# A change to a kernel

A Trainium2 kernel in raw Bass. Each change is traced through the code before it is run; then its result is given, and at the end why.

## The kernel

This version passes the check below. Parts that the changes do not touch are left out, as marked.

~~~python
from contextlib import ExitStack
import numpy as np
import concourse.bass as bass
from concourse import mybir
F32 = mybir.dt.float32
F32R = mybir.dt.float32r
BF16 = mybir.dt.bfloat16
F16 = mybir.dt.float16
FP8 = mybir.dt.float8e4
U32 = mybir.dt.uint32
I32 = mybir.dt.int32
ALU = mybir.AluOpType
ACT = mybir.ActivationFunctionType
AX = mybir.AxisListType
D = 128
TILES = 32
N = TILES * D
CH = 512
CHUNKS = N // CH
TPC = CH // D
# ... lines 21 to 25 left out
HD = D // HEADS
# ... lines 27 to 33 left out
        self.sem, self.base, self.per, self.slots = sem, base, per, slots
        self.credit = per * slots
    def done(self, i):
        return i * self.per + (self.base + self.per * (1 + self.slots))
# ... lines 38 to 41 left out
        self.sem, self.count = sem, 0
# ... lines 43 to 46 left out
class Core:
# ... lines 48 to 50 left out
    def sb(self, name, shape, dt=F32, ctx=None):
        return (ctx or self.ctx).enter_context(self.nc.sbuf_tensor(name, shape, dt))
    def ps(self, name, ctx, shape=(128, CH), dt=F32):
        return ctx.enter_context(self.nc.psum_tensor(name, list(shape), dt))
    def counter(self, name, items, per=1, slots=2):
        if name not in self.counters:
            self.counters[name] = [self.ctx.enter_context(self.nc.semaphore(f"s_{name}")), 0]
        sem, base = self.counters[name]
        self.counters[name][1] += (items + slots) * per
        return Counter(sem, base, per, slots)
# ... lines 61 to 70 left out
def spread(ap, n):
    return ap.unsqueeze(2).to_broadcast([ap.shape[0], ap.shape[1], n])
# ... lines 73 to 78 left out
        ps = [k.ps(f"ps_logit{u}", here) for u in range(2)]
        loaded = k.counter("loaded", 4, 16)
        arrived = [k.counter(f"arrived{u}", PAIRS, 16) for u in range(2)]
        high = k.counter("high", CHUNKS)
        low = k.counter("low", CHUNKS)
        scored = k.counter("scored", CHUNKS)
        kept = k.counter("kept", CHUNKS)
# ... lines 86 to 166 left out
def norm_phase(k, name, add_y=False, routed=0, add_xn=False, router=None, quant=None, rows=False, columns=True):
    nc = k.nc
    turns = bool(columns or router or quant)
    with ExitStack() as here:
# ... lines 171 to 197 left out
        high = k.counter("high", CHUNKS * bool(columns or quant))
        low = k.counter("low", CHUNKS * bool(columns or quant))
        scored = k.counter("scored", CHUNKS * bool(router or quant))
        kept = k.counter("kept", CHUNKS * bool(router or quant))
# ... lines 202 to 204 left out
        link = k.chain("dve_steps")
# ... lines 206 to 334 left out
        def _(dve):
# ... lines 336 to 390 left out
            def split(w):
# ... lines 392 to 408 left out
                if router:
                    for u, c in chunks:
# ... lines 411 to 414 left out
                        else:
                            dve.tensor_tensor(out.rearrange("p (t e) -> p t e", e=E),
                                                       psl[u][:, :TPC * E].rearrange("p (t e) -> p t e", e=E),
                                                       br[:].unsqueeze(1).to_broadcast([128, TPC, E]), ALU.add) \
                                                           .then_inc(kept.sem, 1)
# ... lines 420 to 424 left out
def finish_phase(k, out, routed):
    nc = k.nc
    with ExitStack() as here:
# ... lines 428 to 438 left out
        def _(sp):
# ... lines 440 to 443 left out
            for c in range(CHUNKS):
# ... lines 445 to 447 left out
                sp.dma_start(out[:, cols(c)], k.X[:, cols(c)]).then_inc(stored.sem, 16)
            sp.wait_ge(stored.sem, stored.done(CHUNKS - 1))
NBLOCKS = 96
# ... lines 451 to 453 left out
BLANK = 9 * CH
# ... lines 455 to 461 stand in the diff
            pool.indirect_dma_start(k.in_rows[:], bass.IndirectOffsetOnAxis(ap=k.sent_to[:, j, i:i + 1], axis=0),
                                    rows[:, i], None).then_inc(sem, 16)
def route_phase(k, name, E, top, logits, rule, blocks, size=CH, bias=None, cap=None):
    nc = k.nc
# ... lines 466 to 476 stand in the diff
        before = k.sb(f"{name}_before", [128, 128], BF16, here)
        ones = k.sb(f"{name}_ones", [128, 128], BF16, here)
        bits = k.sb(f"{name}_bits", [128, W * L // TILES], BF16, here)
        chain_mask = k.sb(f"{name}_chain", [128, E * L], F32, here)
# ... lines 481 to 499 stand in the diff
        shifted = k.counter("shifted", curves)
        curved = k.counter("curved", curves)
        const = k.chain("constants")
        link = k.chain("dve_steps")
# ... lines 504 to 509 stand in the diff
        def by_expert(ap):
            return ap.rearrange("p (t e) -> p e t", e=E)
        if bias is not None:
# ... lines 513 to 516 left out
                sp.wait_ge(loaded.sem, loaded.done(0))
# ... lines 518 to 534 stand in the diff
                const(pool, pool.iota(first_row[:], [[cap, E]], base=0, channel_multiplier=0,
                                      allow_small_or_imprecise_dtypes=True))
                const(pool, pool.iota(spare[:].rearrange("p j t -> p (j t)"), [[128, top * TILES]], base=E * cap,
                                      channel_multiplier=1, allow_small_or_imprecise_dtypes=True))
            pool.nop().then_inc(ready.sem, 1)
        @block.scalar
        def _(act):
            act.nop().then_inc(curved.sem, curved.credit)
            act.wait_ge(shifted.sem, shifted.done(0))
            if rule == "sigmoid":
                act.activation(val[:], logits[:], ACT.Sigmoid)
# ... lines 546 to 552 stand in the diff
        @block.tensor
        def _(pe):
# ... lines 555 to 558 left out
            for b in range(banks):
                lo, hi = b * per, min(E, b * per + per)
                if cap is not None:
                    chosen = bits[:].rearrange("p (j t e) -> p e j t", j=top, e=E)[:, lo:hi]
                else:
                    chosen = by_expert(bits[:])[:, lo:hi]
# ... lines 565 to 570 stand in the diff
                dve.nop().then_inc(s.sem, s.credit)
            if bias is not None:
                dve.wait_ge(loaded.sem, loaded.done(0))
            if rule == "sigmoid":
                dve.tensor_tensor(v3(eq[:]), v3(logits[:]),
# ... lines 576 to 592 stand in the diff
                link(dve, dve.tensor_tensor(v3(eq[:]), v3(eq[:]), rev[:].unsqueeze(1).to_broadcast([128, TILES, E]),
# ... lines 594 to 600 stand in the diff
                dve.tensor_copy(bits[:], picks[:].rearrange("p j w -> p (j w)")).then_inc(masks_ready.sem, 1)
            else:
                for j in range(2, top):
                    src = picks[:, 0] if j == 2 else eq[:]
                    link(dve, dve.tensor_tensor(eq[:], src, picks[:, j], ALU.add))
                src = picks[:, 0] if top == 2 else eq[:]
                dve.tensor_tensor(bits[:], src, picks[:, 1], ALU.add).then_inc(masks_ready.sem, 1)
            if rule == "sigmoid":
                dve.wait_ge(masks_ready.sem, masks_ready.done(0))
# ... lines 610 to 616 stand in the diff
                                  ALU.subtract).then_inc(shifted.sem, 1)
                dve.wait_ge(curved.sem, curved.done(1 if last else 0))
            link(dve, dve.tensor_reduce(red[:], tops[:].rearrange("p j t -> p t j"), AX.X, ALU.add))
            link(dve, dve.tensor_scalar(red[:], red[:], 1e-12, None, ALU.max))
            link(dve, dve.reciprocal(red[:], red[:]))
# ... lines 622 to 624 left out
            for b in range(banks):
                part = slice(b * CH, min(E * L, b * CH + CH))
# ... lines 627 to 633 left out
            if cap is None:
                more = over[:, :E * PARTS].rearrange("p (e s) -> p e s", s=PARTS)
# ... lines 636 to 651 left out
            for j in range(top):
                if cap is not None:
                    mine = row[:].rearrange("p (e j t) -> p j t e", j=top, t=TILES)[:, j]
                    link(dve, dve.tensor_tensor(v3(eq[:]), v3(picks[:, j]), valid[:, j], ALU.mult))
                    link(dve, dve.tensor_reduce(ok[:, j], v3(eq[:]), AX.X, ALU.add))
                else:
                    mine = row[:].rearrange("p (e t) -> p t e", t=TILES)
                link(dve, dve.tensor_tensor(v3(eq[:]), v3(picks[:, j]), mine, ALU.mult))
                link(dve, dve.tensor_reduce(at[:, j], v3(eq[:]), AX.X, ALU.add))
            if cap is not None:
                link(dve, dve.tensor_tensor(k.gates[:, :top], k.gates[:, :top], ok[:], ALU.mult))
                link(dve, dve.tensor_tensor(at[:], at[:], spare[:], ALU.subtract))
                link(dve, dve.tensor_tensor(at[:], at[:], ok[:], ALU.mult))
# ... lines 665 to 682 stand in the diff
    WC = 2 * FT * D
    UP = FT * D
    HB = 2 * CH
    func = {"relu": ACT.Relu, "gelu": ACT.Gelu}[kind]
    pre = CHUNKS * shared
    steps = pre + blocks
    outs = (CHUNKS if shared else 0) + blocks
    loads = shared + blocks // max(fixed, 1)
    zb = outs - blocks
    RAW = 3
    ROWS_IN = 4
    with ExitStack() as here:
        raw = k.sb(f"{name}_raw", [128, RAW, WC], F32, here)
        wh = k.sb(f"{name}_wh", [128, 2, WC], F32R, here)
        wl = k.sb(f"{name}_wl", [128, 2, WC], F32R, here)
# ... lines 698 to 701 left out
        hh = k.sb(f"{name}_hh", [128, 2, 2 * HB], F32R, here)
# ... lines 703 to 710 stand in the diff
        psu = [k.ps(f"{name}_psu{u}", here, (128, HB)) for u in range(2)]
        psy = [k.ps(f"{name}_psy{u}", here) for u in range(2)]
        psz = k.ps(f"{name}_psz", here)
        per = 16 * (3 if bias else 1)
        sent = k.counter("rows_sent", TILES * top, 16, slots=0)
        w_in = [k.counter(f"w_in{v}", -(-(loads - v) // RAW), per, slots=1) for v in range(RAW)]
        x_in = [k.counter(f"x_in{v}", -(-(blocks - v) // ROWS_IN), 16, slots=1) for v in range(ROWS_IN)]
        y_out = [k.counter(f"y_out{v}", -(-(blocks - v) // 2), 16 * TPC, slots=0) for v in range(2)]
        placed = k.counter("rows_placed", blocks, slots=0)
        link = k.chain("dve_steps")
# ... lines 721 to 727 stand in the diff
        xsplit = k.counter("x_split", blocks, slots=1)
        first = k.counter("first_product", 2 * steps)
        acted = k.counter("acted", 2 * steps)
        hsplit = k.counter("h_split", 2 * steps)
        second = k.counter("second_product", steps)
# ... lines 733 to 736 left out
        def load_of(t):
            return t % shared if t < pre else shared + (t - pre) // max(fixed, 1)
        def last_use(n):
            if n < shared:
                return pre - shared + n
            return pre + (n - shared + 1) * max(fixed, 1) - 1
# ... lines 743 to 753 left out
        def _(sp):
            for s in w_in + x_in:
                sp.nop().then_inc(s.sem, s.credit)
            def fetch_weights(n):
                v = n % RAW
                there = w_in[v]
                if n >= RAW:
                    sp.wait_ge(down_low.sem, down_low.done(n - RAW))
                if n >= 4 and bias:
                    sp.wait_ge(evac.sem, evac.done(out_of(last_use(n - 4))))
# ... lines 764 to 769 left out
                sp.dma_start(raw[:, v], w_dram[:, bass.ds(e * WC, WC)]).then_inc(there.sem, 16)
                if bias:
                    sp.dma_start(b1[:, n % 4], bias[0][:, bass.ds(e * FT, FT)]).then_inc(there.sem, 16)
                    sp.dma_start(b2[:, n % 4], bias[1][:, bass.ds(e, 1)],
                                 allow_slow_non_contiguous=True).then_inc(there.sem, 16)
            def fetch_rows(b):
                there = x_in[b % ROWS_IN]
                if b >= ROWS_IN:
                    sp.wait_ge(turned.sem, turned.done(b - ROWS_IN))
                    sp.wait_ge(placed.sem, placed.done(b - ROWS_IN))
# ... lines 780 to 783 left out
            sp.wait_ge(sent.sem, sent.done(TILES * top - 1))
            for b in range(ROWS_IN):
                fetch_rows(b)
            for b in range(blocks):
                n = shared + RAW + b // max(fixed, 1)
                if n < loads and b % max(fixed, 1) == 0:
# ... lines 790 to 792 left out
        @block.gpsimd
# ... lines 794 to 829 stand in the diff
        @block.tensor
        def _(pe):
            for s in (turned, first, second, zturned):
# ... lines 833 to 839 left out
            def up(t):
# ... lines 841 to 848 left out
                pe.wait_ge(up_low.sem, up_low.done(load_of(t)))
                for p in range(2):
# ... lines 851 to 854 left out
                    last.then_inc(first.sem, 1)
            def down(t):
                v, o = load_of(t) % 2, out_of(t)
                opens = t >= pre or t % shared == 0
                pe.wait_ge(down_low.sem, down_low.done(load_of(t)))
# ... lines 860 to 893 left out
        def _(act):
            for s in (xhigh, acted):
                act.nop().then_inc(s.sem, s.credit)
            def high(n, part):
                there = w_in[n % RAW]
                act.wait_ge(there.sem, there.done(n // RAW))
                act.activation(wh[:, n % 2, part], raw[:, n % RAW, part], ACT.Copy).then_inc(shared_high.sem, 1)
# ... lines 901 to 917 left out
            def keep_rows(o):
# ... lines 919 to 922 left out
                if b >= 2:
                    act.wait_ge(y_out[b % 2].sem, y_out[b % 2].done(b // 2 - 1))
# ... lines 925 to 944 left out
        def _(dve):
            for s in (up_low, down_low, xsplit, hsplit, evac, zout):
                dve.nop().then_inc(s.sem, s.credit)
            def low(n, part, there, i, kept):
                dve.wait_ge(there.sem, there.done(i))
                dve.tensor_tensor(wl[:, n % 2, part], raw[:, n % RAW, part], wh[:, n % 2, part].bitcast(F32),
                                  ALU.subtract).then_inc(kept.sem, 1)
            def low_up(t):
# ... lines 953 to 992 stand in the diff
                dve.wait_ge(zturned.sem, zturned.free(o))
# ... lines 994 to 997 left out
            def add_shared(o):
# ... lines 999 to 1001 left out
                dve.tensor_tensor(k.X[:, cols(o)], k.X[:, cols(o)], psz[:], ALU.add).then_inc(zout.sem, 1)
            for n in range(shared):
                low(n, slice(0, UP), shared_high, 2 * n, up_low)
                low(n, slice(UP, WC), shared_high, 2 * n + 1, down_low)
            def one(lo, hi):
                blocks_too = lo >= pre
# ... lines 1008 to 1022 stand in the diff
                        evacuate(out_of(t - 1))
                    if blocks_too and t + 2 < hi:
                        low_up(t + 2)
# ... lines 1026 to 1036 stand in the diff
                add_shared(out_of(hi - 1))
            sweeps(one)
def glu_phase(k, name, E, top, blocks, w_dram, shared):
    nc = k.nc
    WC = 3 * D
    UP = 2 * D
    SLOTS = 6
    pre = CHUNKS * shared
    steps = pre + blocks
    loads = shared + blocks
    AHEAD = 2
    ROWS_IN = 4
    B = 256
    TPB = B // D
    OUT = 4
    with ExitStack() as here:
        raw = k.sb(f"{name}_raw", [128, SLOTS, WC], F32, here)
        wh = k.sb(f"{name}_wh", [128, SLOTS, WC], F32R, here)
        wl = k.sb(f"{name}_wl", [128, SLOTS, WC], F32R, here)
        xr = k.select[:, :2 * ROWS_IN * TPB * DW].bitcast(F32).rearrange("p (s t d) -> p s t d", s=ROWS_IN, d=DW)
        xh = k.sb(f"{name}_xh", [128, 2, B], F32R, here)
        xl = k.sb(f"{name}_xl", [128, 2, B], F32R, here)
        gate = k.sb(f"{name}_gate", [128, 2, CH], F32, here)
        hf = k.sb(f"{name}_hf", [128, 2, CH], F32, here)
        hh = k.sb(f"{name}_hh", [128, 4, CH], F32R, here)
# ... lines 1062 to 1071 stand in the diff
        psz = k.ps(f"{name}_psz", here)
        sent = k.counter("rows_sent", TILES * top, 16, slots=0)
        w_in = [k.counter(f"w_in{v}", -(-(loads - v) // SLOTS), 16, slots=1) for v in range(SLOTS)]
# ... lines 1075 to 1081 stand in the diff
        turned = k.counter("x_turned", blocks)
        xhigh = k.counter("x_high", blocks)
        xsplit = k.counter("x_split", blocks, slots=1)
        first = k.counter("first_product", steps)
# ... lines 1086 to 1089 left out
        second = k.counter("second_product", steps, slots=4)
# ... lines 1091 to 1094 left out
        def load_of(t):
            return t % shared if t < pre else shared + t - pre
        def last_use(n):
            return pre - shared + n if n < shared else pre + n - shared
# ... lines 1099 to 1110 left out
        def _(sp):
            for s in w_in + x_in:
                sp.nop().then_inc(s.sem, s.credit)
            def fetch_weights(n):
# ... lines 1115 to 1122 left out
                sp.dma_start(raw[:, v], w_dram[:, bass.ds(e * WC, WC)]).then_inc(there.sem, 16)
            def fetch_rows(b):
                there = x_in[b % ROWS_IN]
                if b >= ROWS_IN:
                    sp.wait_ge(turned.sem, turned.done(b - ROWS_IN))
                    sp.wait_ge(placed.sem, placed.done(b - ROWS_IN))
# ... lines 1129 to 1132 left out
            sp.wait_ge(sent.sem, sent.done(TILES * top - 1))
            for b in range(AHEAD + ROWS_IN):
                fetch_rows(b)
            for b in range(blocks):
                if shared + SLOTS + b < loads:
                    fetch_weights(shared + SLOTS + b)
                if b + AHEAD + ROWS_IN < blocks:
                    fetch_rows(b + AHEAD + ROWS_IN)
# ... lines 1141 to 1155 stand in the diff
            for v in range(OUT):
                pool.wait_ge(y_out[v].sem, y_out[v].done((blocks - 1 - v) // OUT))
        @block.tensor
        def _(pe):
# ... lines 1160 to 1167 left out
            def up(t):
# ... lines 1169 to 1176 left out
                pe.wait_ge(wlow.sem, wlow.done(load_of(t)))
# ... lines 1178 to 1182 left out
                last.then_inc(first.sem, 1)
# ... lines 1184 to 1223 left out
        def _(act):
# ... lines 1225 to 1235 left out
            def high(t):
                act.wait_ge(hidden.sem, hidden.done(t))
                act.wait_ge(second.sem, second.free(t))
                act.activation(hh[:, t % 4, :width(t)], hf[:, t % 2, :width(t)], ACT.Copy).then_inc(hhigh.sem, 1)
# ... lines 1240 to 1245 left out
            def high_weights(n):
# ... lines 1247 to 1250 left out
                act.activation(wh[:, v], raw[:, v], ACT.Copy).then_inc(whigh.sem, 1)
            for n in range(SLOTS):
                high_weights(n)
            def one(lo, hi):
                blocks_too = lo >= pre
# ... lines 1256 to 1281 left out
        def _(dve):
            for s in (wlow, xsplit, hidden, hsplit, evac, zout):
                dve.nop().then_inc(s.sem, s.credit)
            def low(n):
                v = n % SLOTS
                dve.wait_ge(whigh.sem, whigh.done(n))
                dve.tensor_tensor(wl[:, v], raw[:, v], wh[:, v].bitcast(F32), ALU.subtract).then_inc(wlow.sem, 1)
# ... lines 1289 to 1317 stand in the diff
                n = width(t)
                dve.tensor_tensor(hf[:, t % 2, :n], gate[:, t % 2, :n], psu[t % 2][:, CH:CH + n], ALU.mult).then_inc(hidden.sem, 1)
            def split_h(t):
                dve.wait_ge(hhigh.sem, hhigh.done(t))
                n = width(t)
                dve.tensor_tensor(hl[:, t % 4, :n], hf[:, t % 2, :n], hh[:, t % 4, :n].bitcast(F32), ALU.subtract) \
                    .then_inc(hsplit.sem, 1)
            def evacuate(t):
                o = out_of(t)
                dve.wait_ge(second.sem, second.done(t))
                dve.wait_ge(zturned.sem, zturned.free(o))
                dve.tensor_copy(ys[:, o % 2], psy[o % 2][:]).then_inc(evac.sem, 1)
# ... lines 1330 to 1336 stand in the diff
                blocks_too = lo >= pre
                if blocks_too:
                    for n in range(3):
                        low(shared + n)
# ... lines 1341 to 1371 stand in the diff
                    evacuate(hi - 1)
                    add_shared(out_of(hi - 1))
            sweeps(one)
def attention_phase(k, name, kind, w_q=None, w_k=None, w_v=None, w_o=None, b_q=None, b_k=None, b_v=None, b_o=None,
# ... lines 1376 to 1383 left out
    with ExitStack() as here:
# ... lines 1385 to 1399 left out
        if project:
            wraw = k.Y[:, :3 * D]
            wh = k.sb(f"{name}_wh", [D, 3 * D], F32R, here)
            wl = k.sb(f"{name}_wl", [D, 3 * D], F32R, here)
# ... lines 1404 to 1476 left out
        def _(sp):
# ... lines 1478 to 1487 left out
            with sp.Fori(0, CHUNKS // 2) as i:
                for u in range(2):
# ... lines 1490 to 1511 left out
                    for half in range(2):
# ... lines 1513 to 1518 left out
                        for piece, part in enumerate((0, 1, 0)):
                            for h in range(4):
                                row = 4 * HD * piece + HD * h
# ... lines 1522 to 1718 left out
        def _(dve):
# ... lines 1720 to 1730 left out
            def chunk_piece(i, u, q):
# ... lines 1732 to 1735 left out
                if q == 3:
                    dve.wait_ge(padded.sem, padded.free(i * (4 * BPC) + (2 * u * BPC + 7)))
                    if project:
                        dve.wait_ge(pieces.sem, pieces.done(n))
                        src = psm[:]
                    else:
                        dve.wait_ge(v_in.sem, v_in.done(c))
                        src = vtmp[:]
# ... lines 1744 to 1755 left out
                src = psm[:]
                if stable:
# ... lines 1758 to 1764 left out
                    src = ptmp
# ... lines 1766 to 1797 left out
            def normalise(i, j):
# ... lines 1799 to 1805 left out
                dve.tensor_tensor(ost[:, j % 2].rearrange("p (h d) -> p h d", d=HD), o[:, :, :HD],
                                            spread(rs[:, j % 2], HD), ALU.mult).then_inc(onorm.sem, 1)
# ... lines 1808 to 1829 left out
def network(nc, a, out):
    with ExitStack() as ctx:
        k = Core(nc, ctx)
        k.X = k.sb("X", [128, N])
        k.rows = k.sb("Y", [128, TILES, DW])
# ... lines 1835 to 1837 left out
        k.scratch = k.sb("scratch", [128, N // 2])
        k.select = k.sb("select", [128, MAXE * D], BF16)
        k.ident = k.sb("ident", [D, D])
        k.sent_to = k.sb("sent_to", [128, TOP, TILES], U32)
# ... lines 1842 to 1848 stand in the diff
        k.in_rows = nc.dram_tensor("in_rows", (IN_ROWS, DW), F32, kind="Internal").ap()
        k.out_rows = nc.dram_tensor("out_rows", (OUT_ROWS, D), F32, kind="Internal").ap()
        k.blank = k.counter("blank_rows", BLANKS, 16, slots=0)
        def logits(E):
# ... lines 1853 to 1874 left out
def _lay_out(v):
# ... lines 1876 to 1878 left out
    def first(w):
        return w.transpose(1, 0, 2)
    def second(w):
# ... lines 1882 to 1884 left out
        return np.concatenate(parts, axis=2).reshape(D, -1)
# ... lines 1886 to 1928 left out
~~~

## The check

Each version is built for the chip and then run in the instruction-level simulator with its race detector on. The run must end, and the outputs must be finite and agree with the reference within bounds. A version can fail by a data race, a semaphore race, a deadlock, NaN or inf, wrong values, a read of memory that it has not written, or a refusal by the build. The simulator fills memory that was never written with NaN and refuses most reads of bytes that still belong to an earlier tile.

## Change 1, to the kernel above

~~~diff
--- before.py
+++ after.py
@@ -455,7 +455,6 @@
 BLANKS = 7
 IN_ROWS = BLANK * BLANKS
 OUT_ROWS = TOP * N + 95 * 256
-IDX = 8
 def send_rows(k, pool, rows, count, sem):
     for i in range(TILES):
         for j in range(count):
@@ -466,11 +465,15 @@
     W = TILES * E
     L = TILES * (top if cap else 1)
     PARTS = N // size
+    sort = E > 8
+    tpb = size // D
     with ExitStack() as here:
         work = k.sb(f"{name}_work", [128, W], F32, here)
         val = k.sb(f"{name}_val", [128, W], F32, here)
         eq = k.sb(f"{name}_eq", [128, W], F32, here)
         picks = k.sb(f"{name}_picks", [128, top, W], F32, here)
+        best8 = k.sb(f"{name}_best8", [128, TILES, 8], F32, here) if sort else None
+        which8 = k.sb(f"{name}_which8", [128, TILES, 8], U32, here) if sort else None
         tops = k.sb(f"{name}_tops", [128, top, TILES], F32, here)
         rev = k.sb(f"{name}_rev", [128, E], F32, here)
         red = k.sb(f"{name}_red", [128, TILES], F32, here)
@@ -481,19 +484,24 @@
         cum = k.sb(f"{name}_cum", [128, E * L], F32, here)
         row = k.sb(f"{name}_row", [128, E * L], F32, here)
         steps = k.sb(f"{name}_steps", [128, PARTS], F32, here)
-        grid = k.sb(f"{name}_grid", [128, NBLOCKS], F32, here)
+        limit = k.sb(f"{name}_limit", [128, NBLOCKS], F32, here)
+        tab = k.sb(f"{name}_tab", [128, 2], F32, here)
+        diag = k.sb(f"{name}_diag", [128, 2, 128], F32, here)
+        full = k.sb(f"{name}_full", [128, 128], F32, here)
         first_row = k.sb(f"{name}_first", [128, E], F32, here)
         nblk = k.sb(f"{name}_nblk", [128, E], F32, here)
         upto = k.sb(f"{name}_upto", [128, E], F32, here)
         ends = k.sb(f"{name}_ends", [128, E], F32, here)
-        since = k.sb(f"{name}_since", [128, blocks * E], F32, here)
-        over = k.sb(f"{name}_over", [128, max(E * PARTS, blocks * E)], F32, here)
+        past = k.sb(f"{name}_past", [128, E], F32, here)
+        begun = k.sb(f"{name}_begun", [128, E], F32, here)
+        over = k.sb(f"{name}_over", [128, E * PARTS], F32, here)
         at = k.sb(f"{name}_at", [128, top, TILES], F32, here)
         ok = k.sb(f"{name}_ok", [128, top, TILES], F32, here)
         spare = k.sb(f"{name}_spare", [128, top, TILES], F32, here)
         banks = -(-E * L // CH)
         ps_in = [k.ps(f"{name}_ps_in{b}", here) for b in range(banks)]
         ps_all = [k.ps(f"{name}_ps_all{b}", here) for b in range(banks)]
+        ps_tab = k.ps(f"{name}_ps_tab", here)
         br = k.sb(f"{name}_br", [128, E], F32, here) if bias is not None else None
         loaded = k.counter("loaded", 1, 16) if bias is not None else None
         curves = 2 if rule == "sigmoid" else 1 if rule == "logits" else 1
@@ -504,6 +512,8 @@
         ready = k.counter("rev_ready", 1)
         masks_ready = k.counter("masks_ready", 1)
         counted = k.counter("counted", 1)
+        tabled = k.counter("tabled", 1, slots=0)
+        spread_out = k.counter("table_spread", 1, slots=0)
         block = here.enter_context(nc.Block())
         def v3(ap):
             return ap.rearrange("p (t e) -> p t e", e=E)
@@ -518,17 +528,17 @@
         @block.gpsimd
         def _(pool):
             pool.nop().then_inc(ready.sem, ready.credit)
-            const(pool, pool.iota(rev[:], [[-1, E]], base=E, channel_multiplier=0,
+            const(pool, pool.iota(rev[:], [[1, E] if sort else [-1, E]], base=0 if sort else E, channel_multiplier=0,
                                   allow_small_or_imprecise_dtypes=True))
             const(pool, pool.memset(ones[:], 1.0))
             const(pool, pool.affine_select(out=before[:], in_=ones[:], compare_op=ALU.is_gt, fill=0.0,
                                            base=0, pattern=[[1, 128]], channel_multiplier=-1))
             const(pool, pool.iota(steps[:], [[size, PARTS]], base=0, channel_multiplier=0,
                                   allow_small_or_imprecise_dtypes=True))
-            const(pool, pool.iota(grid[:], [[1, NBLOCKS]], base=0, channel_multiplier=0,
-                                  allow_small_or_imprecise_dtypes=True))
-            const(pool, pool.iota(k.rows[:, :, D], [[top * D, TILES]], base=0, channel_multiplier=top,
-                                  allow_small_or_imprecise_dtypes=True))
+            const(pool, pool.memset(full[:], 1.0))
+            const(pool, pool.iota(k.rows[:, :, D:D + top], [[top * D, TILES], [1, top]], base=0,
+                                  channel_multiplier=top, allow_small_or_imprecise_dtypes=True))
+            const(pool, pool.iota(k.ids[:, :blocks * tpb], [[D, blocks * tpb]], base=top * N, channel_multiplier=1))
             const(pool, pool.memset(chain_mask[:], 1.0))
             const(pool, pool.memset(chain_mask[:].rearrange("p (e l) -> p e l", l=L)[:, :, 0:1], 0.0))
             if cap is not None:
@@ -546,7 +556,7 @@
                 act.activation(work[:], eq[:], ACT.Sigmoid).then_inc(curved.sem, 1)
                 act.wait_ge(shifted.sem, shifted.done(1))
                 act.activation(tops[:], tops[:], ACT.Exp).then_inc(curved.sem, 1)
-            elif rule == "logits":
+            elif rule == "logits" or sort:
                 act.activation(tops[:], tops[:], ACT.Exp).then_inc(curved.sem, 1)
             else:
                 act.activation(val[:], eq[:], ACT.Exp).then_inc(curved.sem, 1)
@@ -565,6 +575,9 @@
                 pe.matmul(ps_in[b][:, :(hi - lo) * L], before[:], chosen, start=True, stop=True)
                 last = pe.matmul(ps_all[b][:, :(hi - lo) * L], ones[:], chosen, start=True, stop=True)
             last.then_inc(counted.sem, 1)
+            pe.wait_ge(tabled.sem, tabled.done(0))
+            pe.matmul(ps_tab[:, :256], full[:], diag[:].rearrange("p i b -> p (i b)"), start=True, stop=True) \
+                .then_inc(spread_out.sem, 1)
         @block.vector
         def _(dve):
             for s in (shifted, masks_ready):
@@ -576,17 +589,29 @@
                                               br[:].unsqueeze(1).to_broadcast([128, TILES, E]), ALU.add) \
                                                   .then_inc(shifted.sem, 1)
                 dve.wait_ge(curved.sem, curved.done(0))
-            elif rule == "softmax":
+            elif rule == "softmax" and not sort:
                 link(dve, dve.tensor_reduce(red[:], v3(logits[:]), AX.X, ALU.max))
                 dve.tensor_tensor(v3(eq[:]), v3(logits[:]), spread(red[:], E), ALU.subtract).then_inc(shifted.sem, 1)
                 dve.wait_ge(curved.sem, curved.done(0))
                 link(dve, dve.tensor_reduce(red[:], v3(val[:]), AX.X, ALU.add))
                 link(dve, dve.reciprocal(red[:], red[:]))
                 link(dve, dve.tensor_tensor(v3(work[:]), v3(val[:]), spread(red[:], E), ALU.mult))
-            else:
+            elif not sort:
                 link(dve, dve.tensor_copy(work[:], logits[:]))
             dve.wait_ge(ready.sem, ready.done(0))
-            for j in range(top):
+            if sort:
+                for i in range(TILES):
+                    last = dve.max(best8[:, i], v3(logits[:])[:, i])
+                link(dve, last)
+                for i in range(TILES):
+                    last = dve.max_index(which8[:, i], best8[:, i], v3(logits[:])[:, i])
+                link(dve, last)
+                link(dve, dve.tensor_copy(tops[:].rearrange("p j t -> p t j"), best8[:, :, :top]))
+                link(dve, dve.tensor_copy(k.rows[:, :, D + 4:D + 4 + top], which8[:, :, :top]))
+                for j in range(top):
+                    link(dve, dve.tensor_tensor(v3(picks[:, j]), rev[:].unsqueeze(1).to_broadcast([128, TILES, E]),
+                                                spread(k.rows[:, :, D + 4 + j], E), ALU.is_equal))
+            for j in range(0 if sort else top):
                 best = tops[:, j]
                 link(dve, dve.tensor_reduce(best, v3(work[:]), AX.X, ALU.max))
                 link(dve, dve.tensor_tensor(v3(eq[:]), v3(work[:]), spread(best, E), ALU.is_equal))
@@ -594,7 +619,7 @@
                                             ALU.mult))
                 link(dve, dve.tensor_reduce(red[:], v3(eq[:]), AX.X, ALU.max))
                 link(dve, dve.tensor_tensor(v3(picks[:, j]), v3(eq[:]), spread(red[:], E), ALU.is_equal))
-                link(dve, dve.tensor_scalar(k.rows[:, :, D + 1 + j], red[:], -1.0, float(E), ALU.mult, ALU.add))
+                link(dve, dve.tensor_scalar(k.rows[:, :, D + 4 + j], red[:], -1.0, float(E), ALU.mult, ALU.add))
                 if j + 1 < top:
                     link(dve, dve.scalar_tensor_tensor(work[:], picks[:, j], -BIG, work[:], ALU.mult, ALU.add))
             if cap is not None:
@@ -610,7 +635,7 @@
                 for j in range(top):
                     link(dve, dve.tensor_tensor(eq[:], val[:], picks[:, j], ALU.mult))
                     link(dve, dve.tensor_reduce(tops[:, j], v3(eq[:]), AX.X, ALU.add))
-            if rule != "softmax":
+            if rule != "softmax" or sort:
                 last = rule == "sigmoid"
                 link(dve, dve.tensor_reduce(red[:], tops[:].rearrange("p j t -> p t j"), AX.X, ALU.max))
                 dve.tensor_tensor(tops[:], tops[:], red[:].unsqueeze(1).to_broadcast([128, top, TILES]),
@@ -665,18 +690,23 @@
                 link(dve, dve.tensor_tensor(k.sent_to[:, :top], at[:], spare[:], ALU.add))
             else:
                 link(dve, dve.tensor_copy(k.sent_to[:, :top], at[:]))
-            past = over[:, :blocks * E].rearrange("p (b e) -> p b e", e=E)
-            begun = since[:].rearrange("p (b e) -> p b e", e=E)
-            nth = spread(grid[:, :blocks], E)
-            link(dve, dve.tensor_tensor(past, nth, upto[:].unsqueeze(1).to_broadcast([128, blocks, E]), ALU.is_ge))
-            link(dve, dve.tensor_tensor(begun, nth, nblk[:].unsqueeze(1).to_broadcast([128, blocks, E]), ALU.is_ge))
-            link(dve, dve.tensor_reduce(k.expert_at[:, :blocks], past, AX.X, ALU.add))
-            link(dve, dve.tensor_tensor(begun, begun, past, ALU.subtract))
-            link(dve, dve.tensor_tensor(begun, begun, ends[:].unsqueeze(1).to_broadcast([128, blocks, E]), ALU.mult))
-            link(dve, dve.tensor_reduce(k.limit[:, :blocks], begun, AX.X, ALU.add))
-            link(dve, dve.scalar_tensor_tensor(k.limit[:, :blocks], grid[:, :blocks], -float(size),
-                                               k.limit[:, :blocks], ALU.mult, ALU.add))
-            link(dve, dve.tensor_scalar(k.expert_of[:, :blocks], k.expert_at[:, :blocks], float(E - 1), None, ALU.min))
+            here_b = k.slot[:, 0:1]
+            link(dve, dve.tensor_scalar(past[:], upto[:], here_b, None, ALU.is_le))
+            link(dve, dve.tensor_scalar(begun[:], nblk[:], here_b, None, ALU.is_le))
+            link(dve, dve.tensor_reduce(tab[:, 0:1], past[:], AX.X, ALU.add))
+            link(dve, dve.tensor_tensor(begun[:], begun[:], past[:], ALU.subtract))
+            link(dve, dve.tensor_tensor(begun[:], begun[:], ends[:], ALU.mult))
+            link(dve, dve.tensor_reduce(tab[:, 1:2], begun[:], AX.X, ALU.add))
+            link(dve, dve.scalar_tensor_tensor(tab[:, 1:2], here_b, -float(size), tab[:, 1:2], ALU.mult, ALU.add))
+            link(dve, dve.tensor_scalar(diag[:, 0], k.ident[:], tab[:, 0:1], None, ALU.mult))
+            dve.tensor_scalar(diag[:, 1], k.ident[:], tab[:, 1:2], None, ALU.mult).then_inc(tabled.sem, 1)
+            dve.wait_ge(spread_out.sem, spread_out.done(0))
+            link(dve, dve.tensor_copy(k.expert_at[:, :blocks], ps_tab[:, :blocks]))
+            link(dve, dve.tensor_scalar(k.expert_of[:, :blocks], ps_tab[:, :blocks], float(E - 1), None, ALU.min))
+            link(dve, dve.tensor_copy(limit[:, :blocks], ps_tab[:, 128:128 + blocks]))
+            link(dve, dve.tensor_tensor(k.used[:, :blocks * tpb].rearrange("p (b t) -> p b t", t=tpb),
+                                        k.slot[:, :tpb].unsqueeze(1).to_broadcast([128, blocks, tpb]),
+                                        spread(limit[:, :blocks], tpb), ALU.is_lt))
 def moe_phase(k, name, kind, E, top, blocks, w_dram, bias=None, shared=0, fixed=0):
     nc = k.nc
     FT = 4
@@ -703,8 +733,7 @@
         hl = k.sb(f"{name}_hl", [128, 2, 2 * HB], F32R, here)
         ys = k.sb(f"{name}_ys", [128, 2, CH], F32, here)
         yr = k.sb(f"{name}_yr", [128, 2, TPC, D], F32, here)
-        ids = k.sb(f"{name}_ids", [128, IDX, TPC], U32, here)
-        work = k.sb(f"{name}_work", [128, 3, TPC], F32, here)
+        home = k.sb(f"{name}_home", [128, TPC], U32, here)
         b1 = k.sb(f"{name}_b1", [128, 4, FT], F32, here) if bias else None
         b2 = k.sb(f"{name}_b2", [128, 4, 1], F32, here) if bias else None
         pst = k.ps(f"{name}_pst", here)
@@ -721,7 +750,6 @@
         up_high = k.counter("up_high", loads - shared, slots=0)
         shared_high = k.counter("shared_high", 2 * shared, slots=0)
         up_low = k.counter("up_low", loads)
-        down_high = k.counter("down_high", loads - shared, slots=0)
         down_low = k.counter("down_low", loads)
         turned = k.counter("x_turned", blocks)
         xhigh = k.counter("x_high", blocks)
@@ -794,36 +822,27 @@
         def _(pool):
             pool.wait_ge(k.blank.sem, k.blank.done(BLANKS - 1))
             send_rows(k, pool, k.rows, top, sent.sem)
-            def high(n, part, kept, wait_sem, wait_for):
+            def up_for(b):
+                n = load_of(pre + b)
+                if b > 0 and n == load_of(pre + b - 1):
+                    return
                 there = w_in[n % RAW]
                 pool.wait_ge(there.sem, there.done(n // RAW))
-                if wait_for is not None:
-                    pool.wait_ge(wait_sem, wait_for)
-                pool.tensor_copy(wh[:, n % 2, part], raw[:, n % RAW, part]).then_inc(kept.sem, 1)
-            def up_for(b):
-                n = load_of(pre + b)
-                if b == 0 or n != load_of(pre + b - 1):
-                    high(n, slice(0, UP), up_high, first.sem, first.done(2 * last_use(n - 2) + 1) if n >= 2 else None)
-            def down_for(b):
-                n = load_of(pre + b)
-                if b == 0 or n != load_of(pre + b - 1):
-                    high(n, slice(UP, WC), down_high, second.sem, second.done(last_use(n - 2)) if n >= 2 else None)
+                if n >= 2:
+                    pool.wait_ge(first.sem, first.done(2 * last_use(n - 2) + 1))
+                pool.tensor_copy(wh[:, n % 2, :UP], raw[:, n % RAW, :UP]).then_inc(up_high.sem, 1)
             def return_rows(b):
                 pool.wait_ge(placed.sem, placed.done(b))
                 pool.wait_ge(zout.sem, zout.done(zb + b))
                 for i in range(TPC):
-                    pool.indirect_dma_start(k.out_rows[:], bass.IndirectOffsetOnAxis(ap=ids[:, b % IDX, i:i + 1], axis=0),
+                    n = b * TPC + i
+                    pool.indirect_dma_start(k.out_rows[:], bass.IndirectOffsetOnAxis(ap=k.ids[:, n:n + 1], axis=0),
                                             yr[:, b % 2, i], None).then_inc(y_out[b % 2].sem, 16)
-            up_for(0)
-            down_for(0)
-            up_for(1)
-            down_for(1)
-            up_for(2)
+            for b in range(3):
+                up_for(b)
             for b in range(blocks):
                 if b + 3 < blocks:
                     up_for(b + 3)
-                if b + 2 < blocks:
-                    down_for(b + 2)
                 return_rows(b)
             for v in range(2):
                 pool.wait_ge(y_out[v].sem, y_out[v].done((blocks - 1 - v) // 2))
@@ -953,40 +972,34 @@
                 n = load_of(t)
                 if t == pre or n != load_of(t - 1):
                     low(n, slice(0, UP), up_high, n - shared, up_low)
-            def low_down(t):
+            def split_down(t):
                 n = load_of(t)
-                if t == pre or n != load_of(t - 1):
-                    low(n, slice(UP, WC), down_high, n - shared, down_low)
+                if t > pre and n == load_of(t - 1):
+                    return
+                hi, lo, src = wh[:, n % 2, UP:], wl[:, n % 2, UP:], raw[:, n % RAW, UP:]
+                dve.wait_ge(w_in[n % RAW].sem, w_in[n % RAW].done(n // RAW))
+                if n >= 2:
+                    dve.wait_ge(second.sem, second.done(last_use(n - 2)))
+                link(dve, dve.tensor_copy(hi, src))
+                dve.tensor_tensor(lo, src, hi.bitcast(F32), ALU.subtract).then_inc(down_low.sem, 1)
             def split_x(b):
                 dve.wait_ge(xhigh.sem, xhigh.done(b))
                 dve.tensor_tensor(xl[:, b % 2], pst[:], xh[:, b % 2].bitcast(F32), ALU.subtract).then_inc(xsplit.sem, 1)
             def place(b, step):
                 row = xr[:, b % ROWS_IN]
-                spare = top * N + b * CH
-                mine = k.expert_at[:, b:b + 1]
                 if step == 0:
                     dve.wait_ge(x_in[b % ROWS_IN].sem, x_in[b % ROWS_IN].done(b // ROWS_IN))
-                    link(dve, dve.scalar_tensor_tensor(work[:, 0], row[:, :, D + 1], mine, row[:, :, D],
+                    link(dve, dve.scalar_tensor_tensor(home[:], row[:, :, D + 4], k.expert_at[:, b:b + 1], row[:, :, D],
                                                        ALU.not_equal, ALU.add))
-                elif step == 1:
-                    link(dve, dve.scalar_tensor_tensor(work[:, 1], k.slot[:, :TPC], float(spare), work[:, 0],
-                                                       ALU.add, ALU.subtract))
-                elif step == 2:
-                    link(dve, dve.scalar_tensor_tensor(work[:, 2], k.slot[:, :TPC], k.limit[:, b:b + 1], work[:, 1],
-                                                       ALU.is_lt, ALU.mult))
                 else:
-                    if b >= IDX:
-                        dve.wait_ge(y_out[b % 2].sem, y_out[b % 2].done((b - IDX) // 2))
-                    dve.scalar_tensor_tensor(ids[:, b % IDX], k.slot[:, :TPC], float(spare), work[:, 2],
-                                             ALU.add, ALU.subtract).then_inc(placed.sem, 1)
-            def split_h(t, extra=None):
+                    mine = slice(b * TPC, b * TPC + TPC)
+                    dve.copy_predicated(k.ids[:, mine], k.used[:, mine], home[:]).then_inc(placed.sem, 1)
+            def split_h(t):
                 for p in range(2):
                     part = slice(p * HB, p * HB + HB)
                     dve.wait_ge(acted.sem, acted.done(2 * t + p))
                     dve.tensor_tensor(hl[:, t % 2, part], hf[:, p], hh[:, t % 2, part].bitcast(F32), ALU.subtract) \
                         .then_inc(hsplit.sem, 1)
-                    if extra is not None:
-                        place(extra, p + 1)
             def evacuate(o):
                 n = load_of(last_step(o))
                 dve.wait_ge(second.sem, second.done(last_step(o)))
@@ -1008,15 +1021,15 @@
                 if blocks_too:
                     low_up(lo)
                     split_x(0)
-                    low_down(lo)
+                    split_down(lo)
                     if lo + 1 < hi:
                         low_up(lo + 1)
-                    for step in range(4):
+                    for step in range(2):
                         place(0, step)
                 split_h(lo)
                 if blocks_too and lo + 1 < hi:
                     split_x(1)
-                    for step in range(4):
+                    for step in range(2):
                         place(1, step)
                 for t in range(lo, hi):
                     if t > lo and closes(t - 1):
@@ -1026,11 +1039,11 @@
                         split_x(t + 2 - pre)
                         place(t + 2 - pre, 0)
                     if t + 1 < hi:
-                        split_h(t + 1, t + 2 - pre if blocks_too and t + 2 < hi else None)
+                        split_h(t + 1)
+                        if blocks_too and t + 2 < hi:
+                            place(t + 2 - pre, 1)
                         if blocks_too:
-                            low_down(t + 1)
-                        if blocks_too and t + 2 < hi:
-                            place(t + 2 - pre, 3)
+                            split_down(t + 1)
                     if t > lo and closes(t - 1):
                         add_shared(out_of(t - 1))
                 evacuate(out_of(hi - 1))
@@ -1062,10 +1075,8 @@
         hl = k.sb(f"{name}_hl", [128, 4, CH], F32R, here)
         ys = k.sb(f"{name}_ys", [128, 2, CH], F32, here)
         yr = k.sb(f"{name}_yr", [128, OUT, TPB, D], F32, here)
-        ids = k.sb(f"{name}_ids", [128, IDX, TPB], U32, here)
-        work = k.sb(f"{name}_work", [128, 3, TPB], F32, here)
+        home = k.sb(f"{name}_home", [128, TPB], U32, here)
         match = k.sb(f"{name}_match", [128, TPB, top], F32, here)
-        nth = k.sb(f"{name}_nth", [128, top], F32, here)
         pst = k.ps(f"{name}_pst", here)
         psu = [k.ps(f"{name}_psu{u}", here, (128, 2 * CH)) for u in range(2)]
         psy = [k.ps(f"{name}_psy{u}", here) for u in range(2)]
@@ -1075,7 +1086,6 @@
         x_in = [k.counter(f"x_in{v}", -(-(blocks - v) // ROWS_IN), 16, slots=1) for v in range(ROWS_IN)]
         y_out = [k.counter(f"y_out{v}", -(-(blocks - v) // OUT), 16 * TPB, slots=0) for v in range(OUT)]
         placed = k.counter("rows_placed", blocks, slots=0)
-        nth_made = k.counter("nth_made", 1, slots=0)
         link = k.chain("dve_steps")
         whigh = k.counter("up_high", loads, slots=0)
         wlow = k.counter("up_low", loads)
@@ -1141,15 +1151,13 @@
         @block.gpsimd
         def _(pool):
             pool.wait_ge(k.blank.sem, k.blank.done(BLANKS - 1))
-            for j in range(top):
-                last = pool.memset(nth[:, j:j + 1], float(j))
-            last.then_inc(nth_made.sem, 1)
             send_rows(k, pool, k.rows, top, sent.sem)
             def return_rows(b):
                 pool.wait_ge(placed.sem, placed.done(b))
                 pool.wait_ge(evac.sem, evac.done(CHUNKS + b))
                 for i in range(TPB):
-                    pool.indirect_dma_start(k.out_rows[:], bass.IndirectOffsetOnAxis(ap=ids[:, b % IDX, i:i + 1], axis=0),
+                    n = b * TPB + i
+                    pool.indirect_dma_start(k.out_rows[:], bass.IndirectOffsetOnAxis(ap=k.ids[:, n:n + 1], axis=0),
                                             yr[:, b % OUT, i], None).then_inc(y_out[b % OUT].sem, 16)
             for b in range(blocks):
                 return_rows(b)
@@ -1289,29 +1297,17 @@
             def split_x(b):
                 dve.wait_ge(xhigh.sem, xhigh.done(b))
                 dve.tensor_tensor(xl[:, b % 2], pst[:, :B], xh[:, b % 2].bitcast(F32), ALU.subtract).then_inc(xsplit.sem, 1)
-            def place(b, steps):
+            def place(b, step):
                 row = xr[:, b % ROWS_IN]
-                spare = top * N + b * B
-                if 0 in steps:
+                if step == 0:
                     dve.wait_ge(x_in[b % ROWS_IN].sem, x_in[b % ROWS_IN].done(b // ROWS_IN))
-                    link(dve, dve.scalar_tensor_tensor(match[:], row[:, :, D + 1:D + 1 + top], k.expert_at[:, b:b + 1],
-                                                       nth[:].unsqueeze(1).to_broadcast([128, TPB, top]),
-                                                       ALU.is_equal, ALU.mult))
-                if 1 in steps:
-                    link(dve, dve.tensor_reduce(work[:, 0], match[:], AX.X, ALU.add))
-                if 2 in steps:
-                    link(dve, dve.tensor_tensor(work[:, 0], work[:, 0], row[:, :, D], ALU.add))
-                if 3 in steps:
-                    link(dve, dve.scalar_tensor_tensor(work[:, 1], k.slot[:, :TPB], float(spare), work[:, 0],
-                                                       ALU.add, ALU.subtract))
-                if 4 in steps:
-                    link(dve, dve.scalar_tensor_tensor(work[:, 2], k.slot[:, :TPB], k.limit[:, b:b + 1], work[:, 1],
-                                                       ALU.is_lt, ALU.mult))
-                if 5 in steps:
-                    if b >= IDX:
-                        dve.wait_ge(y_out[b % OUT].sem, y_out[b % OUT].done((b - IDX) // OUT))
-                    dve.scalar_tensor_tensor(ids[:, b % IDX], k.slot[:, :TPB], float(spare), work[:, 2],
-                                             ALU.add, ALU.subtract).then_inc(placed.sem, 1)
+                    link(dve, dve.scalar_tensor_tensor(match[:], row[:, :, D + 4:D + 4 + top], k.expert_at[:, b:b + 1],
+                                                       row[:, :, D:D + top], ALU.is_equal, ALU.mult))
+                elif step == 1:
+                    link(dve, dve.tensor_reduce(home[:], match[:], AX.X, ALU.add))
+                else:
+                    mine = slice(b * TPB, b * TPB + TPB)
+                    dve.copy_predicated(k.ids[:, mine], k.used[:, mine], home[:]).then_inc(placed.sem, 1)
             def product(t):
                 dve.wait_ge(gated.sem, gated.done(t))
                 dve.wait_ge(hsplit.sem, hsplit.free(t))
@@ -1330,7 +1326,6 @@
             def add_shared(o):
                 dve.wait_ge(zturned.sem, zturned.done(o))
                 dve.tensor_tensor(k.X[:, cols(o)], k.X[:, cols(o)], psz[:], ALU.add).then_inc(zout.sem, 1)
-            dve.wait_ge(nth_made.sem, nth_made.done(0))
             for n in range(shared):
                 low(n)
             def one(lo, hi):
@@ -1341,31 +1336,29 @@
                 for t in range(lo, lo + AHEAD):
                     if blocks_too:
                         split_x(t - pre)
-                        place(t - pre, range(6))
+                        for step in range(3):
+                            place(t - pre, step)
                     product(t)
                     if t == lo:
                         split_h(t)
                 if blocks_too:
                     split_x(AHEAD)
-                    place(AHEAD, range(6))
+                    for step in range(3):
+                        place(AHEAD, step)
                 for t in range(lo, hi):
                     if t > lo and closes(t - 1):
                         evacuate(t - 1)
                     more = t + AHEAD + 1 - pre if blocks_too and t + AHEAD + 1 < hi else None
                     if more is not None:
-                        place(more, (0,))
+                        place(more, 0)
                         split_x(more)
-                        place(more, (1,))
+                        place(more, 1)
                         low(load_of(t + AHEAD + 1))
-                        place(more, (2,))
+                        place(more, 2)
                     if t + AHEAD < hi:
                         product(t + AHEAD)
-                    if more is not None:
-                        place(more, (3,))
                     if t + 1 < hi:
                         split_h(t + 1)
-                    if more is not None:
-                        place(more, (4, 5))
                     if t > lo and closes(t - 1):
                         add_shared(out_of(t - 1))
                 if closes(hi - 1):
@@ -1842,7 +1835,8 @@
         k.gates = k.sb("gates", [128, TOP, TILES])
         k.expert_of = k.sb("expert_of", [128, NBLOCKS], I32)
         k.expert_at = k.sb("expert_at", [128, NBLOCKS])
-        k.limit = k.sb("limit", [128, NBLOCKS])
+        k.ids = k.sb("ids", [128, 2 * NBLOCKS], U32)
+        k.used = k.sb("used", [128, 2 * NBLOCKS], U32)
         k.slot = k.sb("slot", [128, TPC])
         k.mov_rows, k.stat_rows = (nc.dram_tensor(f"{s}_rows", (128, 2 * N), F32, kind="Internal").ap()
                                    for s in ("mov", "stat"))
~~~

### Trace

1. Hunks in order.
 - `IDX` goes.
 - Route buffers: `best8`, `which8`, `limit`, `tab`, `diag`, `full`, `past`, `begun` and PSUM `ps_tab` are added. `grid` and `since` go, and `over` shrinks.
 - Counters `tabled` and `spread_out` are added with slots=0.
 - Pool constants: `rev` ascends when sorting, row columns D..D+top-1 are filled, and `k.ids` gets an iota.
 - ACT takes the Exp-of-tops branch for `sort`. PE gets a 256-column matmul.
 - DVE gets a max/max_index selection, expert columns move to D+4+j, and a new block table yields `expert_at`, `expert_of`, `limit`, `k.used`.
 - MoE: `home` replaces `ids` and `work`, `down_high` goes, `split_down` moves to DVE, and `place` has two steps.
 - GLU: `nth` and `nth_made` go, and `place` has three steps.
 - Globals: `k.ids` and `k.used` replace `k.limit`.

2. Row layout. Writes are `k.rows[:, :, D:D+top]` and D+4+j, so top=4 needs DW of at least 136. The line that sets DW is left out. The index value is top*128*i + top*p + j, and j=0 equals the old base. For top up to 4 the two column groups are disjoint. The old code already reached D+4 at top=4. The width stays unproven, with nothing printed against it.

3. Sorted selection. `dve.max` takes a row of E>8 fp32 values and gives 8 in descending order; `max_index` gives their positions. `link(dve, last)` follows each loop of 32, so the last of in-order instructions is waited for before the results are read. `which8` (U32) is converted into fp32 columns by a linked copy. `rev` is now 0..E-1, and `picks` compares it with that column. The `ready` wait stands in front, so `rev` is written.
 Does softmax survive without the full denominator? exp(top-max) divided by the sum of tops equals the renormalised softmax, and the printed `tensor_reduce(red, tops)` with the reciprocal applies to every rule. The values agree.
 What of sigmoid with E>8? The sort would read raw `logits` instead of the biased scores. The router sizes are left out; ACT's sigmoid branch comes first and nothing printed combines the two.

4. Curve handshake for sorted softmax. DVE increments `shifted` once, at the subtraction in `if rule != "softmax" or sort`. ACT waits `shifted.done(0)` and increments `curved` once. DVE waits `curved.done(0)`, since `last` is False. With curves=1 the counts match.

5. Block table. `here_b = k.slot[:, 0:1]` holds p if slot is p+128t, as its earlier use requires. `past` is upto<=p and `begun` is nblk<=p, the old comparisons transposed. `tab[:,0]` counts ended experts; `tab[:,1]` is the selected end minus p*size. The diagonal times a column of values, summed by `full`, gives each tab value in column b on all partitions. blocks up to 96 fits the 128 columns. Each product is 1.0 times an integer below 2^24 in magnitude plus zeros. Output is 256 fp32 = 1 KiB, inside one bank.
 Is `full` written before PE reads it? Pool's constants precede `ready`, DVE waits `ready`, and PE waits `tabled`, which DVE raises later.
 Is diag[:,0] complete? It is linked before diag[:,1] carries the increment. With slots=0, `done(0)` is base+1: one increment, no credit.

6. PSUM in route: 2*banks+1. `OUT_ROWS` with 95 blocks of 256 fits E=32 and top=4 (64+31). E*L is then 1024 uncapped: 2 banks, 5 in total. Four banks per group would overflow, but would need E*L above 1536; the printed constants do not lead there.

7. `k.used` and `k.ids`. ids[p,n] = top*N + 128n + p. Old: top*N + b*CH + 128t + p with n=4b+t, the same. For 256-row blocks n=2b+t: b=94 gives n=189, under 192. For 512-row blocks, 48 blocks fit; top=4, E=8 gives 39. `used` is slot<limit as 1 or 0 in U32. The old blend chose home where slot<limit, and the predicated copy does the same.
 Overwriting by a later layer? Pool ends each expert phase with waits on every `y_out`, so the indirect DMAs have landed before its next iota.

8. Removed `y_out` wait before ids: with IDX=8 it guarded slot reuse. 60-guard aside Nothing is left to guard. `yr` keeps its ACT wait `y_out[b % 2].done(b // 2 - 1)` in MoE.

9. `split_down`. It waits on `w_in` for n, then on `second.done(last_use(n - 2))` before overwriting `wh` and `wl` of n%2. With fixed=1, shared=0: n=0 and 1 have no wait; n=2 at t+1=2 waits second(0), already awaited by evacuate(0) in trip t=1; the last, n=blocks-1, waits second(blocks-3). The hi copy is linked before lo reads it. Raw reuse waits `down_low`, after both DVE's read and, through `up_high` to `up_low` on the same DVE queue, Pool's read. PE now gets the hi weights through `down_low` as well. Pool's queue only loses waits. No cycle appears.

10. MoE `home`, a single buffer. place(0,1) reads it in an unlinked `copy_predicated`; then split_h(0), split_x(1), and place(1,0) writes it. Is that write-after-read ordered? Those waits (`acted`, `xhigh`, `x_in`) do not depend on place(0,1), and in steady state `split_down` links only when weights change. Both accesses are on VectorE. The Trainium skill calls that queue strict FIFO and says the next op does not start until the pipe empties, with stale reads measured for read-after-write. The later write follows the read in the same queue, so the bytes read cannot be the new ones. A detector stricter on same-engine reuse would flag it; this is the narrowest spot.
 The read-after-write, `home` into the predicated copy, is linked.

11. GLU `place`. match = (expert equal)*(base+j), and the sum gives the home row. Before home is rewritten, the linked `match` operation of the next block has finished, behind the earlier predicated copy. The reduce writes a U32 `home` from fp32 addends, with one nonzero term. Is an integer-output add reduction acceptable to the builder? The arithmetic is fp32 inside and exact below 2^24, output is 4 bytes wide, but the precision check could object to a non-fp32 result. The Trainium skill does not say. Garbage rows are masked by `used`. Row buffers are refilled only after `placed.done(b-4)`.

12. Removed `nth_made`: its producer and its wait both go. `match`'s second operand now comes from the row itself, loaded under `x_in`.

13. Space. Globals grow by 1536-384=1152 bytes per partition; MoE and GLU scratch shrink slightly. Route loses `since`, 95*32*4=12160 bytes, against about 4 KiB added. The growth is small.

14. Weighing. No certain fault was found. The residual risks are the U32 add reduction at build, the unlinked reuse of `home`, and the unseen DW and router sizes. The riskiest new access is place(1,0) writing `home`, closed by VectorE's in-order queue. The forecast is a pass, with a build refusal the likeliest alternative.

Verdict before the run: it passes the check (chance of passing: 66 in 100).

### Result

The version was refused by the build.

~~~text
ValueError: Not accumulating in float32! This might be a precision bug. Fix or silence `with nc.allow_low_precision(reason=...):`
  line 1367, in _: sweeps(one)
  line 1119, in sweeps: one(pre, steps)
  line 1340, in one: place(t - pre, step)
  line 1307, in place: link(dve, dve.tensor_reduce(home[:], match[:], AX.X, ALU.add))
~~~

## Trying a fix

Step 11 found it. The message stops at line 1307, GLU's `tensor_reduce` of the F32 `match` into `home`, declared U32. The sum must be taken in an F32 tile and then converted by a copy; MoE's elementwise write of its U32 `home` is no reduction and stays.

~~~diff
--- before.py
+++ after.py
@@ -1077,4 +1077,5 @@
         yr = k.sb(f"{name}_yr", [128, OUT, TPB, D], F32, here)
         home = k.sb(f"{name}_home", [128, TPB], U32, here)
+        summed = k.sb(f"{name}_summed", [128, TPB], F32, here)
         match = k.sb(f"{name}_match", [128, TPB, top], F32, here)
         pst = k.ps(f"{name}_pst", here)
@@ -1305,5 +1306,6 @@
                                                        row[:, :, D:D + top], ALU.is_equal, ALU.mult))
                 elif step == 1:
-                    link(dve, dve.tensor_reduce(home[:], match[:], AX.X, ALU.add))
+                    link(dve, dve.tensor_reduce(summed[:], match[:], AX.X, ALU.add))
+                    link(dve, dve.tensor_copy(home[:], summed[:]))
                 else:
                     mine = slice(b * TPB, b * TPB + TPB)
~~~

The reduction now ends in float32, and the copy turns an integer below 2^24 into U32 exactly. Both operations are linked, so the copy reads a finished sum and `copy_predicated` a finished `home`. The new tile takes 8 bytes per partition. No semaphore that another engine waits for changes. What remains is a fault that the refusal hid: the operand types of `copy_predicated`, or MoE's single `home`, rewritten without a link. A pass is the likelier outcome. Chance of passing: 80 in 100.

The patched version failed with a data race.

~~~text
RaceCondition: Single-core race (core 0)
WRITE(m0_home) without proper synchronization with prior op READ(m0_home) which is DVE instruction #186, but this WRITE is only synchronized with DVE instructions through #185.
Prior Instruction I-3233 : DVE CopyPredicated wait:S[s_dve_steps]>=48 out=[dt.uint32@ids_set:[[192, 128], [1, 4]]] in=[dt.uint32@used_set:[[192, 128], [1, 4]], dt.uint32@m0_home_set:[[4, 128], [1, 4]]]  update:S[s_rows_placed]++1
[cut]
~~~

### A second try, on top of the first

The first fault is gone: the build ends, and a race that it hid now shows. Instruction #186 is a `CopyPredicated` reading four U32 columns of `m0_home`, so MoE's `place(b, 1)`; it raises only `placed`. The next block's `place` at step 0 writes the same `home`, knowing DVE's progress through #185 only. Step 10 named this spot and wrongly took the queue's order for enough. Change 1's single `home` set it off, with its read left unlinked. The rewrite must follow a wait that covers the read. Two halves supply it: block b+1's linked write comes after block b's read, and its wait precedes block b+2's write. GLU already has linked operations between its read and the next write of `home`.

~~~diff
--- before.py
+++ after.py
@@ -734,5 +734,5 @@
         ys = k.sb(f"{name}_ys", [128, 2, CH], F32, here)
         yr = k.sb(f"{name}_yr", [128, 2, TPC, D], F32, here)
-        home = k.sb(f"{name}_home", [128, TPC], U32, here)
+        home = k.sb(f"{name}_home", [128, 2, TPC], U32, here)
         b1 = k.sb(f"{name}_b1", [128, 4, FT], F32, here) if bias else None
         b2 = k.sb(f"{name}_b2", [128, 4, 1], F32, here) if bias else None
@@ -990,9 +990,9 @@
                 if step == 0:
                     dve.wait_ge(x_in[b % ROWS_IN].sem, x_in[b % ROWS_IN].done(b // ROWS_IN))
-                    link(dve, dve.scalar_tensor_tensor(home[:], row[:, :, D + 4], k.expert_at[:, b:b + 1], row[:, :, D],
+                    link(dve, dve.scalar_tensor_tensor(home[:, b % 2], row[:, :, D + 4], k.expert_at[:, b:b + 1], row[:, :, D],
                                                        ALU.not_equal, ALU.add))
                 else:
                     mine = slice(b * TPC, b * TPC + TPC)
-                    dve.copy_predicated(k.ids[:, mine], k.used[:, mine], home[:]).then_inc(placed.sem, 1)
+                    dve.copy_predicated(k.ids[:, mine], k.used[:, mine], home[:, b % 2]).then_inc(placed.sem, 1)
             def split_h(t):
                 for p in range(2):
~~~

Block b+1 writes the other half, and its link waits for an instruction issued after block b's `CopyPredicated`; block b+2 may then rewrite the first half. This holds in the opening steps and in the steady loop, where step 0 and step 1 alternate block by block. The tile grows by 16 bytes per partition, and no count changes. A later fault may still be hidden, in `split_down`, in the GLU phase or in the values. A pass is likely. Chance of passing: 81 in 100.

The patched version passed the check.

The pass confirms both repairs together: the F32 sum with its copy, and the two halves of MoE's `home`. The patch cures both faults for the check and was not run on a chip. The halves cost 16 bytes per partition, and GLU gains one tile and one linked copy per block; the predicated copy and the single GLU `home` stay. The first repair was also run alone and met the race; the second was not run without the first. The first try said that the sum must be taken in an F32 tile; the message also names `nc.allow_low_precision(reason=...)` as a way to silence the builder, which no run tried. The body of `link` is left out: that it raises `dve_steps` and makes DVE wait for it is read from its use and from the report's `wait:S[s_dve_steps]>=48`.

## Why change 1 failed

The rule comes from the message: the builder refuses this add reduction because its result is not float32, unless the code silences the rule with `nc.allow_low_precision`. Before the change the GLU sum went into `work[:, 0]`, an F32 tile, and the conversion to U32 came in the final `scalar_tensor_tensor` into `ids`, which is no reduction.

The second rule comes from the race report. Between two DVE instructions the detector counts order only as far as a completion that a wait of DVE or an explicit drain covers; a place in the same queue is not enough. A wait on a later DVE compute instruction also covers the earlier ones. The old MoE `place` read `work[:, 2]` in its last, unlinked step, but the next block's linked steps 0 and 1 came before `work[:, 2]` was written again. The change made `home` both the output of step 0 and the input of the unlinked last step, so no linked operation was sure to stand between.

On a chip. The build refuses this version, so no program exists and nothing reaches a chip.

The trace in hindsight. Step 11 reached the exact line. It asked "Is an integer-output add reduction acceptable to the builder?" and wrote that "the precision check could object to a non-fp32 result", but answered with exactness below 2^24 and left the question open. Exact values do not satisfy a check on dtype. The diff showed the decisive contrast: the removed reduction wrote F32 `work[:, 0]`, the new one writes U32 `home`. Step 14 wrote "No certain fault was found", although the refusal precedes every simulated schedule.

Step 10 found the second fault and wrote that "A detector stricter on same-engine reuse would flag it". Step 14 then called the access "closed by VectorE's in-order queue". The race detector is part of the check and did flag it. Step 11's ordering for the GLU `home` holds: the linked `match` is issued after the earlier predicated copy, and its wait precedes the next write of `home`. The patched version keeps that single GLU `home` and passed.

To carry over. When a change retargets a `tensor_reduce` with `ALU.add` from a float32 scratch tile to an integer tile, check the output dtype against the builder's float32 accumulation rule; exact small integers do not exempt it, though an explicit `nc.allow_low_precision(reason=...)` silences it. When it also folds several scratch tiles into one, check that a wait or an explicit drain covers the last read before the next write, even on one engine.
